# Centred gate weights in a named constant, and the statistics of the attention output rows in per-quarter buffers

A Trainium2 kernel in raw Bass, reviewed for correctness before it was run.

## The reference

~~~python
import numpy as np
import jax
import jax.numpy as jnp
def _softmax(x, axis=-1):
    return jax.nn.softmax(x, axis=axis)
def _gelu(x):
    return jax.nn.gelu(x, approximate=True)
def _silu(x):
    return jax.nn.silu(x)
def _sigmoid(x):
    return jax.nn.sigmoid(x)
def _layernorm(x, axis=-1, eps=1e-05):
    m = jnp.mean(x, axis=axis, keepdims=True)
    v = jnp.var(x, axis=axis, keepdims=True)
    return (x - m) / jnp.sqrt(v + eps)
def _scatter_add(tgt, idx, src, axis=0):
    return tgt.at[idx].add(src)
def _segment_sum(src, seg, n):
    return jax.ops.segment_sum(src, seg, n)
kernel_name = 'mk_macaron_d1_jaxref_r4_1d1b89'
def setup_inputs(seed: int=0):
    np.random.seed(seed)
    _w = jnp.asarray
    def _L0_attn_setup():
        import jax, jax.numpy as jnp
        import numpy as np
        from jax import lax
        B, S, D, F = (2, 1024, 256, 1024)
        LN_EPS = 1e-06
        def _layer_norm(x, scale, bias):
            mu = jnp.mean(x, axis=-1, keepdims=True)
            var = jnp.mean(jnp.square(x - mu), axis=-1, keepdims=True)
            return (x - mu) * lax.rsqrt(var + LN_EPS) * scale + bias
        def _gate_loop(q, k, v, a):
            kv = (k * v).astype(jnp.complex64)
            def comb(e1, e2):
                a1, x1 = e1
                a2, x2 = e2
                return (a1 * a2, a2 * x1 + x2)
            _, h = lax.associative_scan(comb, (a, kv), axis=1)
            return q.astype(jnp.complex64) * h
        key = jax.random.key(seed)
        ks = jax.random.split(key, 12)
        sd = 1.0 / np.sqrt(D)
        sf = 1.0 / np.sqrt(F)
        return {'x': jax.random.normal(ks[0], (B, S, D), jnp.float32), 'Wq': jax.random.normal(ks[1], (D, D), jnp.float32) * sd, 'Wk': jax.random.normal(ks[2], (D, D), jnp.float32) * sd, 'Wv': jax.random.normal(ks[3], (D, D), jnp.float32) * sd, 'Wa': jax.random.normal(ks[4], (D, 2 * D), jnp.float32) * sd, 'Wg': jax.random.normal(ks[5], (D, D), jnp.float32) * sd, 'Wo': jax.random.normal(ks[6], (D, D), jnp.float32) * sd, 'ln1_scale': jnp.ones((D,), jnp.float32), 'ln1_bias': jnp.zeros((D,), jnp.float32), 'W1': jax.random.normal(ks[7], (D, F), jnp.float32) * sd, 'b1': jax.random.normal(ks[8], (F,), jnp.float32) * 1e-06, 'W2': jax.random.normal(ks[9], (F, D), jnp.float32) * sf, 'b2': jax.random.normal(ks[10], (D,), jnp.float32) * 1e-06, 'ln2_scale': jnp.ones((D,), jnp.float32), 'ln2_bias': jnp.zeros((D,), jnp.float32)}
    _L0_attn_in = _L0_attn_setup()
    def _L0_ffn_setup():
        import jax, jax.numpy as jnp
        import numpy as np
        NUM_EXPERTS = 8
        CAPACITY = 160
        key = jax.random.key(seed)
        ks = jax.random.split(key, 5)
        D, E, F = (256, NUM_EXPERTS, 1024)
        inputs = jax.random.normal(ks[0], (2, 512, D), dtype=jnp.float32)
        gate_w = jax.random.normal(ks[1], (D, E), dtype=jnp.float32) * 0.02
        gate_b = jnp.zeros((E,), dtype=jnp.float32)
        w1 = jax.random.normal(ks[2], (E, D, F), dtype=jnp.float32) * 0.02
        b1 = jnp.zeros((E, F), dtype=jnp.float32)
        w2 = jax.random.normal(ks[3], (E, F, D), dtype=jnp.float32) * 0.02
        b2 = jnp.zeros((E, D), dtype=jnp.float32)
        return {'inputs': inputs, 'gate_w': gate_w, 'gate_b': gate_b, 'w1': w1, 'b1': b1, 'w2': w2, 'b2': b2}
    _L0_ffn_in = _L0_ffn_setup()
    _d = {'L0_attn_x': _L0_attn_in['x'], 'L0_attn_Wq': _L0_attn_in['Wq'], 'L0_attn_Wk': _L0_attn_in['Wk'], 'L0_attn_Wv': _L0_attn_in['Wv'], 'L0_attn_Wa': _L0_attn_in['Wa'], 'L0_attn_Wg': _L0_attn_in['Wg'], 'L0_attn_Wo': _L0_attn_in['Wo'], 'L0_attn_ln1_scale': _L0_attn_in['ln1_scale'], 'L0_attn_ln1_bias': _L0_attn_in['ln1_bias'], 'L0_attn_W1': _L0_attn_in['W1'], 'L0_attn_b1': _L0_attn_in['b1'], 'L0_attn_W2': _L0_attn_in['W2'], 'L0_attn_b2': _L0_attn_in['b2'], 'L0_attn_ln2_scale': _L0_attn_in['ln2_scale'], 'L0_attn_ln2_bias': _L0_attn_in['ln2_bias'], 'L0_ffn_gate_w': _L0_ffn_in['gate_w'], 'L0_ffn_gate_b': _L0_ffn_in['gate_b'], 'L0_ffn_w1': _L0_ffn_in['w1'], 'L0_ffn_b1': _L0_ffn_in['b1'], 'L0_ffn_w2': _L0_ffn_in['w2'], 'L0_ffn_b2': _L0_ffn_in['b2']}
    _x0 = _d['L0_attn_x']
    _d['L0_attn_x'] = jax.random.normal(jax.random.fold_in(jax.random.key(seed), 1), (4, 1024, 256), dtype=_x0.dtype)
    del _x0
    return _d
def reference(L0_attn_x, L0_attn_Wq, L0_attn_Wk, L0_attn_Wv, L0_attn_Wa, L0_attn_Wg, L0_attn_Wo, L0_attn_ln1_scale, L0_attn_ln1_bias, L0_attn_W1, L0_attn_b1, L0_attn_W2, L0_attn_b2, L0_attn_ln2_scale, L0_attn_ln2_bias, L0_ffn_gate_w, L0_ffn_gate_b, L0_ffn_w1, L0_ffn_b1, L0_ffn_w2, L0_ffn_b2):
    def _L0_attn_ref(x, Wq, Wk, Wv, Wa, Wg, Wo, ln1_scale, ln1_bias, W1, b1, W2, b2, ln2_scale, ln2_bias):
        import jax, jax.numpy as jnp
        import numpy as np
        from jax import lax
        B, S, D, F = (2, 1024, 256, 1024)
        LN_EPS = 1e-06
        def _layer_norm(x, scale, bias):
            mu = jnp.mean(x, axis=-1, keepdims=True)
            var = jnp.mean(jnp.square(x - mu), axis=-1, keepdims=True)
            return (x - mu) * lax.rsqrt(var + LN_EPS) * scale + bias
        def _gate_loop(q, k, v, a):
            kv = (k * v).astype(jnp.complex64)
            def comb(e1, e2):
                a1, x1 = e1
                a2, x2 = e2
                return (a1 * a2, a2 * x1 + x2)
            _, h = lax.associative_scan(comb, (a, kv), axis=1)
            return q.astype(jnp.complex64) * h
        q = x @ Wq
        k = x @ Wk
        v = x @ Wv
        a = x @ Wa
        a_real, a_imag = jnp.split(a, 2, axis=-1)
        a_c = a_real + 1j * a_imag
        magnitude = jnp.abs(a_c)
        phase = jnp.angle(a_c)
        a_c = jax.nn.sigmoid(magnitude).astype(jnp.complex64) * jnp.exp(1j * phase)
        g = x.astype(jnp.complex64) @ Wg.astype(jnp.complex64)
        y = _gate_loop(q, k, v, a_c)
        y = y * (g * jax.nn.sigmoid(g))
        y = y @ Wo.astype(jnp.complex64)
        y = y.real
        y = _layer_norm(y + x, ln1_scale, ln1_bias)
        h = jax.nn.gelu(y @ W1 + b1)
        out = h @ W2 + b2
        out = _layer_norm(out + y, ln2_scale, ln2_bias)
        return out
    def _L0_ffn_ref(inputs, gate_w, gate_b, w1, b1, w2, b2):
        import jax, jax.numpy as jnp
        import numpy as np
        NUM_EXPERTS = 8
        CAPACITY = 160
        D = inputs.shape[-1]
        tokens = inputs.reshape(-1, D)
        logits = tokens @ gate_w + gate_b
        probs = jax.nn.softmax(logits, axis=-1)
        expert_idx = jnp.argmax(probs, axis=-1)
        mask1 = jax.nn.one_hot(expert_idx, NUM_EXPERTS, dtype=jnp.float32)
        pos = jnp.sum(jnp.cumsum(mask1, axis=0) * mask1, axis=-1) - 1.0
        pos = pos.astype(jnp.int32)
        keep = (pos < CAPACITY).astype(jnp.float32)
        gate_prob = jnp.sum(probs * mask1, axis=-1)
        pos_oh = jax.nn.one_hot(pos, CAPACITY, dtype=jnp.float32)
        sec_mask = mask1[:, :, None] * pos_oh[:, None, :] * keep[:, None, None]
        combine_weights = sec_mask * gate_prob[:, None, None]
        dispatch = jnp.einsum('nec,nd->ecd', sec_mask, tokens)
        h = jax.nn.gelu(jnp.einsum('ecd,edf->ecf', dispatch, w1) + b1[:, None, :])
        expert_out = jnp.einsum('ecf,efd->ecd', h, w2) + b2[:, None, :]
        out = jnp.einsum('nec,ecd->nd', combine_weights, expert_out)
        return out.reshape(inputs.shape)
    x = L0_attn_x
    x = x + 0.5 * _L0_ffn_ref(_layernorm(x, axis=-1), L0_ffn_gate_w, L0_ffn_gate_b, L0_ffn_w1, L0_ffn_b1, L0_ffn_w2, L0_ffn_b2)
    x = x + _L0_attn_ref(_layernorm(x, axis=-1), L0_attn_Wq, L0_attn_Wk, L0_attn_Wv, L0_attn_Wa, L0_attn_Wg, L0_attn_Wo, L0_attn_ln1_scale, L0_attn_ln1_bias, L0_attn_W1, L0_attn_b1, L0_attn_W2, L0_attn_b2, L0_attn_ln2_scale, L0_attn_ln2_bias)
    x = x + 0.5 * _L0_ffn_ref(_layernorm(x, axis=-1), L0_ffn_gate_w, L0_ffn_gate_b, L0_ffn_w1, L0_ffn_b1, L0_ffn_w2, L0_ffn_b2)
    return x
_drawn_inputs = setup_inputs
def setup_inputs(seed=0):
    import zlib
    import numpy as np
    out = dict(_drawn_inputs(seed))
    spreads = {'L0_attn_ln1_scale': (1.0, 0.2),
     'L0_attn_ln1_bias': (0.0, 0.1),
     'L0_attn_ln2_scale': (1.0, 0.2),
     'L0_attn_ln2_bias': (0.0, 0.1),
     'L0_ffn_gate_b': (0.0, 0.768),
     'L0_ffn_b1': (0.0, 0.8),
     'L0_ffn_b2': (0.0, 0.8)}
    factors = {'L0_attn_b1': 8.0,
     'L0_attn_b2': 8.0,
     'L0_ffn_gate_w': 4.526,
     'L0_ffn_w1': 5.902,
     'L0_ffn_w2': 5.551}
    for name, (base, spread) in spreads.items():
        noise = np.random.default_rng([zlib.crc32(name.encode()), seed]).standard_normal(out[name].shape)
        drawn = base * np.exp(spread * noise) if base else spread * noise
        out[name] = jnp.asarray(drawn.astype(out[name].dtype))
    for name, factor in factors.items():
        out[name] = (out[name] * factor).astype(out[name].dtype)
    return out
~~~

## The kernel before

This version passed the check below.

Parts that the change does not touch are left out, as marked.

~~~python
from contextlib import ExitStack
import concourse.bass as bass
from concourse import mybir
F32 = mybir.dt.float32
F32R = mybir.dt.float32r
BF16 = mybir.dt.bfloat16
I32 = mybir.dt.int32
ALU = mybir.AluOpType
ACT = mybir.ActivationFunctionType
AX = mybir.AxisListType.X
P = 128
BATCH, SEQ, D, F = 4, 1024, 256, 1024
N = BATCH * SEQ
NE, CAP = 8, 160
SLOTS = NE * CAP
KD, KF = D // P, F // P
NT = N // P
BT = 512
JT = BT // P
NB = N // BT
XB = 2
FIRST_FULL, LAST_FULL = 3, 5
W1_PIECES = (6, 7)
RB = 4
ST = SLOTS // P
TURN_IN = (range(0, 2), range(2, 5), range(5, ST))
ROUTES = (((0, NT // 2), (NT // 2, NT)), ((0, NT),))
NPART = 9
CT = NT // 2
GE = 4
NG = NE // GE
GT = GE * CAP // P
GS = GE * CAP
QT = 2
QW = QT * P
RE, IM, KK, VV, GG, QQ = range(6)
NPR = 6
WE = KD * F + KF * D
TWO_PI = 6.2831845
HALF_PI = 1.5707963
TURN = 0.15915494309189535
SIGN = -2147483648
TINY = 1e-30
LN_EPS, LN_EPS_IN = 1e-6, 1e-5
BIG = 8192.0
FIRST_STEPS = (
# ... lines 47 to 83 left out
STEPS = (
# ... lines 85 to 101 left out
LAST_STEPS = (
# ... lines 103 to 160 left out
class Chain:
    def __init__(self, eng, sem):
        self.eng, self.sem, self.base, self.n = eng, sem, 0, 0
    def step(self, ins):
        ins.then_inc(self.sem, 1)
        self.n += 1
        return self.n
    def after(self, n=None):
        n = self.n if n is None else n
        self.eng.wait_ge(self.sem, self.base + n)
    def link(self, ins):
        self.step(ins)
        self.after()
class Block:
# ... lines 175 to 179 left out
    def plus(self, k):
        return Block(self.i, self.c + k)
class Semaphores:
    def __init__(self, nc):
        self.nc, self.all = nc, []
    def new(self, name):
        self.all.append(self.nc.alloc_semaphore(name=name))
        return self.all[-1]
    def __enter__(self):
        return self
    def __exit__(self, *_):
        self.nc.all_engine_barrier()
        self.nc.clear_and_free_semaphores(self.all)
        self.nc.all_engine_barrier()
def norm_rows(nc, out, x, mean, rstd):
    return nc.vector.tensor_scalar(out, x, mean, rstd, ALU.subtract, ALU.mult)
def macaron_kernel(nc, x, wq, wk, wv, wa, wg, wo, ln1_s, ln1_b, w1, b1, w2, b2, ln2_s, ln2_b,
                   gate_w, gate_b, ew1, eb1, ew2, eb2, out):
    x_mid = nc.dram_tensor("x_mid", [N, D], F32, kind="Internal").ap()
    z_mid = nc.dram_tensor("z_mid", [N, D], F32, kind="Internal").ap()
    xf = x.rearrange("b s d -> (b s) d")
    outf = out.rearrange("b s d -> (b s) d")
    ctx = ExitStack()
    with ctx:
        def sb(name, shape, dt, c=ctx):
            return c.enter_context(nc.sbuf_tensor(name, shape, dt))
        cst = dict(
            ident=sb("ident", [P, P], F32),
            iota_p=sb("iota_p", [P, P, CT], BF16),
            before_m1=sb("before_m1", [P, P], BF16),
            ones=sb("ones", [P, P], F32), ones_h=sb("ones_h", [P, P], BF16),
            desc=sb("desc", [P, NE], F32),
            tile_no=sb("tile_no", [P, ST], F32),
            tok=sb("tok", [P, NT, 2], BF16),
            not_first={n: sb(f"not_first{n}", [P, NE, n], F32) for n in (NT // 2, NT)},
            mean_rstd=sb("mean_rstd", [P, NT, 2], F32),
            gate_w=sb("gate_w_sb", [P, KD, NE], F32), gate_b=sb("gate_b_sb", [P, NE], F32),
            eb=sb("eb", [NE * KF, P], F32), eb2r=sb("eb2r", [NE * KD, P], F32),
            b1t=sb("b1t", [P, NE * KF], F32), b2t=sb("b2t", [P, NE * KD], F32),
            eps_in=sb("eps_in", [P, ST], F32), eps_ln=sb("eps_ln", [P, ST], F32),
            minus_half=sb("minus_half", [P, ST], F32),
            logits=sb("logits", [P, NT, NE], F32),
            ln1s=sb("ln1s", [P, KD], F32), ln1b=sb("ln1b", [P, KD], F32), b1=sb("b1_t", [P, KF], F32),
        )
        w_in_h, w_in_l = sb("w_in_h", [P, KD, NPR * D], F32R), sb("w_in_l", [P, KD, NPR * D], F32R)
        wo_f = sb("wo_f", [P, KD, D], F32)
        w1_h, w1_l = sb("w1_h", [P, KD, F], F32R), sb("w1_l", [P, KD, F], F32R)
        w2_h, w2_l = sb("w2_h", [P, KF, D], F32R), sb("w2_l", [P, KF, D], F32R)
        ring0 = sb("ring0", [P, WE], F32)
        dense = dict(w_in_h=w_in_h, w_in_l=w_in_l, wo_f=wo_f, w1_h=w1_h, w1_l=w1_l,
                     w2_h=w2_h, w2_l=w2_l)
        dense_src = (wa, wk, wv, wg, wq, wo, w1, w2)
        bank = [ctx.enter_context(nc.psum_tensor(f"bank{k}", [P, 512], F32)) for k in range(8)]
        expert_half_step(nc, 0, xf, x_mid, xf, (ln1_s, ln1_b, b1), bank, cst, ring0, gate_w, gate_b, ew1, eb1,
                         ew2, eb2, dense, dense_src)
        attention(nc, x_mid, z_mid, outf, bank, cst, dense, ring0, ew1, ew2, w1, b2, ln1_b, ln2_s, ln2_b)
        expert_half_step(nc, 1, outf, outf, None, None, bank, cst, ring0, gate_w, gate_b, ew1, eb1, ew2, eb2, None,
                         None)
def expert_half_step(nc, turn, src, dst, copy_from, norms, bank, cst, ring0, gate_w, gate_b, ew1, eb1, ew2, eb2,
                     dense, dense_src):
    first = turn == 0
    with ExitStack() as ctx:
        sems = ctx.enter_context(Semaphores(nc))
        def sb(name, shape, dt):
            return ctx.enter_context(nc.sbuf_tensor(f"{name}_{turn}", shape, dt))
        def sem(name):
            return sems.new(f"{name}_{turn}")
        ring = [ring0] + [sb(f"ring{s}", [P, WE], F32) for s in range(1, GE)]
        xg = sb("xg", [P, ST, D], F32)
# ... lines 249 to 251 left out
        eot = sb("eot", [P, KD, GS], F32)
        xo = sb("xo", [P, GT, D], F32)
        hot = sb("hot", [P, NT // CT, P, CT], BF16)
        val_tok = sb("val_tok", [P, NT, 2, ST], BF16)
        val_row = xo[:].rearrange("p a d -> p (a d)")[:, 0:NT * 6 * ST // 2].bitcast(BF16).rearrange(
            "p (t v a) -> p t v a", v=6, a=ST)
        val_gate = sb("val_gate", [P, NT, 3, ST], BF16)
        part = sb("part", [P, NT, NPART], BF16)
        warm = sb("warm", [P, 2], F32)
        scratch = eot[:].rearrange("p k n -> p (k n)")
        shifted_l, exp_l, top_l, pos_l = [scratch[:, k * NT * NE:(k + 1) * NT * NE] for k in range(4)]
        mask, seen = sb("mask", [P, NT * NE], BF16), sb("seen", [P, NT * NE], BF16)
        top, best, base, pos, late, tile_f, total, prob = [sb(f"r1{k}", [P, NT], F32) for k in range(8)]
        row_f = sb("row_f", [P, NT], BF16)
        slot_i, tile_i = [sb(f"r1i{k}", [P, NT], I32) for k in range(2)]
        rest = [sb(f"rest{k}", [P, NT, 2], F32) for k in range(2)]
        grest = [sb(f"grest{k}", [P, NT], F32) for k in range(2)]
        hot_a = scratch[:, 4 * NT * NE:4 * NT * NE + NT * ST // 2].bitcast(BF16).rearrange("p (t a) -> p t a", a=ST)
        routes = ROUTES[turn]
# ... lines 271 to 367 left out
        def _(sp):
            if first:
                sp.dma_start(cst["gate_w"][:], gate_w.rearrange("(k p) e -> p k e", p=P)).then_inc(gp_in, 16)
                sp.dma_start(cst["gate_b"][:], gate_b.partition_broadcast(P)).then_inc(gp_in, 16)
                sp.dma_start(cst["eb"][:], eb1.rearrange("e (m p) -> (e m) p", p=P)).then_inc(gp_in, 16)
# ... lines 373 to 404 left out
        def _(pool):
            own = Chain(pool, gps)
            nc.gpsimd.memset(warm[:], 0.5).then_inc(warm_in, 1)
            if first:
# ... lines 409 to 415 left out
                for t in cst["not_first"].values():
                    own.step(nc.gpsimd.memset(t[:], 1.0))
                own.step(nc.gpsimd.memset(gate_wide[:], 0.0))
                own.step(nc.gpsimd.memset(cst["eps_in"][:], LN_EPS_IN))
                own.step(nc.gpsimd.memset(cst["eps_ln"][:], LN_EPS))
                own.step(nc.gpsimd.memset(cst["minus_half"][:], -0.5))
                put(cst["iota_p"][:], [[1, P], [0, CT]])
                put(cst["desc"][:], [[-1, NE]], base=NE)
                put(cst["tile_no"][:], [[1, ST]])
                put(cst["tok"][:, :, 0], [[P, NT]])
                put(cst["tok"][:, :, 1], [[0, NT]], rows=1)
                own.after()
                own.step(nc.gpsimd.affine_select(out=cst["ident"][:], in_=cst["ident"][:], compare_op=ALU.not_equal,
# ... lines 429 to 435 left out
                for n in range(NB):
                    rs = cst["mean_rstd"][:, n * JT:(n + 1) * JT, 1]
                    pool.wait_ge(var_ready, n + 1)
                    own.link(nc.gpsimd.tensor_tensor(rs, rs, cst["eps_in"][:, 0:JT], ALU.add))
                    nc.gpsimd.tensor_tensor(rs, rs, cst["minus_half"][:, 0:JT], ALU.pow).then_inc(rstd_ready, 1)
            pool.wait_ge(idx_ready, 1)
# ... lines 442 to 446 left out
                pool.wait_ge(copied, 16)
            pool.wait_ge(idx_s_ready, 1)
            for a in range(ST):
                pool.wait_ge(xo_ready, a + 1)
                nc.gpsimd.indirect_dma_start(
                    out=dst, out_offset=bass.IndirectOffsetOnAxis(ap=idx_s[:, a:a + 1], axis=0),
                    in_=xo[:, a % GT, :], in_offset=None, bounds_check=N - 1,
                    oob_is_err=False).then_inc(scattered[a % GT], 16)
            for k in range(GT):
                pool.wait_ge(scattered[k], 16 * NG)
        @block.vector
        def _(v):
            own = Chain(v, dve)
            V = nc.vector
            if first:
                v.wait_ge(made, 1)
                v.wait_ge(bt_ready, 1)
                own.step(V.tensor_copy(cst["b1t"][:], bank[4][:, 0:NE * KF]))
                V.tensor_copy(cst["b2t"][:], bank[4][:, NE * KF:NE * (KF + KD)]).then_inc(bt_done, 1)
                v.wait_ge(sum_ready, 1)
                zeros = NB // 2 * NE - NE
                V.scalar_tensor_tensor(gate_wide[:, :, zeros:zeros + NE],
                                       bank[5][:, 0:NE].unsqueeze(1).to_broadcast([P, KD, NE]), -1.0 / D,
                                       cst["gate_w"][:], ALU.mult, ALU.add).then_inc(gate_ready, 1)
            def row_stats(n):
                v.wait_ge(x_in[n % RB], 16 * (n // RB) + 16)
                at = n % 2 * JT
                for t in range(JT):
                    own.step(V.bn_stats(st[:, at + t, :], xc[n % RB][:, t, :]))
                own.after()
                for t in range(JT):
                    ins = V.bn_aggr(cst["mean_rstd"][:, n * JT + t, :], st[:, at + t, :])
                    if t < JT - 1:
                        own.step(ins)
                ins.then_inc(var_ready, 1)
            def small(c, nt):
                return cst[c][:].unsqueeze(1).to_broadcast([P, nt, NE])
            def over(t, nt):
                return t.unsqueeze(1).to_broadcast([P, NE, nt])
            def row_logits(b, ts):
                nb = len(range(*ts)) // JT
                v.wait_ge(rstd_ready, ts[1] // JT)
                v.wait_ge(back_ready, b + 1)
                lg = cst["logits"][:, slice(*ts), :]
                rs = cst["mean_rstd"][:, slice(*ts), 1].rearrange("p (n j) -> p n j", j=JT)
                own.link(V.tensor_tensor(
                    lg.rearrange("p (n j) e -> p n j e", j=JT),
                    bank[7][:, b * P:(b + 1) * P].rearrange("p (j n e) -> p n j e", j=JT, e=NE),
                    rs.unsqueeze(3).to_broadcast([P, nb, JT, NE]), ALU.mult))
                own.link(V.tensor_tensor(lg, lg, small("gate_b", nb * JT), ALU.add))
            def choose(b, ts):
                c, nt = slice(*ts), ts[1] - ts[0]
                lg = cst["logits"][:, c, :]
                own.link(V.reduce_max(top[:, c], lg, AX))
                V.tensor_tensor(by_expert(shifted_l, ts), lg.rearrange("p t e -> p e t"), over(top[:, c], nt),
                                ALU.subtract).then_inc(shifted, 1)
                v.wait_ge(shifted, b + 1)
                own.link(V.scalar_tensor_tensor(by_expert(top_l, ts), by_expert(shifted_l, ts), 0.0,
                                                cst["desc"][:].unsqueeze(2).to_broadcast([P, NE, nt]), ALU.is_equal,
                                                ALU.mult))
                own.link(V.reduce_max(best[:, c], by_tile(top_l, ts), AX))
                own.link(V.tensor_tensor(by_expert(mask, ts), by_expert(top_l, ts), over(best[:, c], nt), ALU.is_equal))
                e = slice(ts[0] * NE, ts[1] * NE)
                V.tensor_tensor_scan(seen[:, e], cst["not_first"][nt][:].rearrange("p e t -> p (e t)"), mask[:, e], 0.0, ALU.mult,
                                     ALU.add).then_inc(seen_ready, 1)
                own.step(V.tensor_scalar(base[:, c], best[:, c], -float(CAP), float(NE * CAP), ALU.mult, ALU.add))
            def place(b, ts):
                c, nt = slice(*ts), ts[1] - ts[0]
                v.wait_ge(count_ready, b + 1)
                own.link(V.tensor_tensor(by_expert(pos_l, ts), by_expert(mask, ts), by_expert(bank[3], ts), ALU.mult))
                own.link(V.reduce_sum(pos[:, c], by_tile(pos_l, ts), AX))
                own.step(V.tensor_scalar(late[:, c], pos[:, c], float(CAP), BIG, ALU.is_ge, ALU.mult))
                own.link(V.tensor_tensor(slot_i[:, c], pos[:, c], base[:, c], ALU.add))
                own.link(V.tensor_scalar(tile_i[:, c], slot_i[:, c], 7, None, ALU.logical_shift_right))
                own.step(V.tensor_tensor(tile_f[:, c], tile_i[:, c], late[:, c], ALU.add))
                own.link(V.scalar_tensor_tensor(row_f[:, c], tile_i[:, c], -float(P), slot_i[:, c], ALU.mult, ALU.add))
                own.link(V.tensor_tensor(hot_a[:, c, :], cst["tile_no"][:].unsqueeze(1).to_broadcast([P, nt, ST]),
                                         tile_f[:, c].unsqueeze(2).to_broadcast([P, nt, ST]), ALU.is_equal))
                own.step(V.tensor_tensor(val_tok[:, c, :, :], hot_a[:, c, :].unsqueeze(2).to_broadcast([P, nt, 2, ST]),
# ... lines 526 to 545 left out
            def gate_split():
# ... lines 547 to 551 left out
                three_parts([part[:, :, 6 + k] for k in range(3)], prob[:], [r[:] for r in grest])
                val_parts(val_gate, (0, NT), slice(6, 9)).then_inc(gate_val, 1)
            last = len(routes) - 1
            if first:
                v.wait_ge(gate_ready, 1)
                for n in range(NB - 1):
                    row_stats(n)
# ... lines 559 to 561 left out
            for b, ts in enumerate(routes):
# ... lines 563 to 572 left out
                for t in range(*ts, CT):
                    val_parts(val_row, (t, t + CT), slice(0, 6)).then_inc(row_val, 1)
            v.wait_ge(rows_listed, 1)
            own.link(V.reduce_sum(mr[:], bank[0][:, 0:6 * ST].rearrange("p (q k a) -> p a q k", k=3, a=ST),
# ... lines 577 to 591 left out
            own.after()
            V.tensor_tensor(idx_s[:], ids[:], empty[:], ALU.add).then_inc(idx_s_ready, 1)
            if first:
                v.wait_ge(wo_in, 16)
# ... lines 596 to 613 left out
            for a in range(ST):
# ... lines 615 to 617 left out
                V.scalar_tensor_tensor(xo[:, a % GT, :], bank[6 + a % 2][:, 0:D], gate[:, a:a + 1], xg[:, a, :],
                                       ALU.mult, ALU.add).then_inc(xo_ready, 1)
        @block.scalar
        def _(act):
            S = nc.scalar
# ... lines 623 to 662 left out
        def _(pe):
            T = nc.tensor
            ident = cst["ident"]
            if first:
# ... lines 667 to 675 left out
                def row_turn(n):
# ... lines 677 to 679 left out
                    if n == 1:
                        pe.wait_ge(gate_ready, 1)
                    for d in range(KD):
                        for j in range(JT):
# ... lines 684 to 801 left out
def attention(nc, x_mid, z_mid, outf, bank, cst, dense, ring0, ew1, ew2, w1, b2, ln1_b, ln2_s, ln2_b):
    with ExitStack() as ctx:
        sems = ctx.enter_context(Semaphores(nc))
        def sb(name, shape, dt=F32):
            return ctx.enter_context(nc.sbuf_tensor(name, shape, dt))
# ... lines 807 to 825 left out
        ht_h, ht_l = sb("ht_h", [P, KF, QW], F32R), sb("ht_l", [P, KF, QW], F32R)
        xo = sb("xq", [P, QT, D])
        x3 = sb("x3", [P, QT, D])
        x3t = sb("x3t", [P, KD, QW])
        b1_t = cst["b1"]
# ... lines 831 to 837 left out
        spare, spare_v = sb("spare", [P, 3]), sb("spare_w", [P, 1])
        stz, stq = sb("stz", [P, JT, 6]), [sb(f"stq{k}", [P, QT, 6]) for k in range(3)]
        mvz, rsz, shz = sb("mvz", [P, JT, 2]), sb("rsz", [P, JT]), sb("shz", [P, JT])
        shq = [sb(f"shq{k}", [P, QT]) for k in range(2)]
        mvq = [sb(f"mvq{k}", [P, QT, 2]) for k in range(3)]
        rsq = [sb(f"rsq{k}", [P, QT]) for k in range(3)]
        proj = bank[0:2]
        upb = bank[2:4]
# ... lines 846 to 854 left out
        o_stored = sem("o_stored")
        zvar, zrstd, z_ready, zh_ready = sem("zvar"), sem("zrstd"), sem("z_ready"), sem("zh_ready")
        proj_ready = [sem(f"proj_ready{k}") for k in range(2)]
        proj_read = [sem(f"proj_read{k}") for k in range(2)]
        squares, m2_ready, rho, im_used = sem("squares"), sem("m2_ready"), sem("rho"), sem("im_used")
        den_done, inverted, t_done = sem("den_done"), sem("inverted"), sem("t_done")
        angle, phi, rounded, frac, trig = sem("angle"), sem("phi"), sem("rounded"), sem("frac"), sem("trig")
        gate_done, rotated = sem("gate_done"), sem("rotated")
        half_ready, ygf, ygh, yg_done = sem("half_ready"), sem("ygf"), sem("ygh"), sem("yg_done")
        wo_ready, o_attn_read = sem("wo_ready"), sem("o_attn_read")
        var = [sem(f"var{k}") for k in range(3)]
        rstd = [sem(f"rstd{k}") for k in range(3)]
        n_ready, nt_ready, yf_ready, yt_ready = sem("n_ready"), sem("nt_ready"), sem("yf_ready"), sem("yt_ready")
        up_ready = [sem(f"upq_ready{k}") for k in range(2)]
        gelu_done = [sem(f"geluq_done{k}") for k in range(2)]
        h_split, down_ready, o_ffn_read = sem("h_split"), sem("downq_ready"), sem("o_ffn_read")
        xb_ready, x_ready, x3_ready = sem("xb_ready"), sem("x_ready"), sem("x3_ready")
        x3t_ready, x3t_done, lgq_ready, lgq_done = sem("x3t_ready"), sem("x3t_done"), sem("lgq_ready"), sem("lgq_done")
        def wait(eng, s, value):
            if not isinstance(value, int) or value > 0:
                eng.wait_ge(s, value)
        def tiles(b, q):
            return slice(b.n * JT + q * QT, b.n * JT + (q + 1) * QT)
        def is_first(b):
            return isinstance(b.i, int) and b.c == 0
        def run(eng, do, own, per):
            for k, name, j in FIRST_STEPS:
                if name in do:
                    at = Block(0, k)
                    do[name](at, j)
            for n in range(FIRST_FULL, LAST_FULL):
                for k, name, j in STEPS:
                    if name in do:
                        at = Block(0, n + k)
                        do[name](at, j)
            for k, name, j in LAST_STEPS:
                if name in do:
                    at = Block(0, NB + k)
                    do[name](at, j)
        block = ctx.enter_context(nc.Block())
        @block.sync
        def _(sp):
            def load_z(b, j):
                rows = x_mid[bass.ds(b.n * BT, BT), :].rearrange("(j p) d -> p j d", p=P)
# ... lines 899 to 925 left out
        def _(pool):
            G = nc.gpsimd
# ... lines 928 to 935 left out
            G.memset(rsz[:], 0.0).then_inc(par_ready, 1)
            def power(rs, mv, eps, n, done, shift=None):
                own.step(G.tensor_tensor(rs[:], mv[:, :, 1], cst[eps][:, 0:n], ALU.add))
                if shift is not None:
                    own.step(G.tensor_tensor(shift[:], mv[:, :, 0], minus_one[:, 0:n], ALU.mult))
                own.after()
                ins = G.tensor_tensor(rs[:], rs[:], cst["minus_half"][:, 0:n], ALU.pow)
                if shift is not None:
                    own.link(ins)
                    ins = G.tensor_tensor(shift[:], shift[:], rs[:], ALU.mult)
                ins.then_inc(done, 1)
            def z_stats(b, j):
                pool.wait_ge(zvar, b.n + 1)
                power(rsz, mvz, "eps_in", JT, zrstd, shz)
            def z_norm(b, j):
                rows = z_mid[bass.ds(b.n * BT, BT), :].rearrange("(j p) d -> p j d", p=P)
                pool.wait_ge(z_ready, b.n + 1)
                pool.dma_start(rows, zb[b.par][:]).then_inc(z_stored[b.par], 16)
            def mix_stats(b, q):
                pool.wait_ge(var[0], 2 * b.n + (q + 1))
                power(rsq[0], mvq[0], "eps_ln", QT, rstd[0], shq[0])
            def mix_norm(b, q):
                if is_first(b):
                    pool.wait_ge(par_in, 16 * 6)
                pool.wait_ge(xr_in[q], b.n * 16 + 16)
                G.tensor_tensor(xr[q][:], xr[q][:], ln2b_b[:].unsqueeze(1).to_broadcast([P, QT, D]),
                                ALU.add).then_inc(xb_ready, 1)
            def out_stats(b, q):
                pool.wait_ge(var[1], 2 * b.n + (q + 1))
                power(rsq[1], mvq[1], "eps_ln", QT, rstd[1])
            def out_norm(b, q):
                rows = outf[bass.ds(b.n * BT + q * QW, QW), :].rearrange("(j p) d -> p j d", p=P)
                pool.wait_ge(x_ready, 2 * b.n + (q + 1))
                pool.dma_start(rows, xo[:]).then_inc(o_stored, 16)
                pool.wait_ge(var[2], 2 * b.n + (q + 1))
                power(cst["mean_rstd"][:, tiles(b, q), 1], cst["mean_rstd"][:, tiles(b, q), :], "eps_in", QT, rstd[2], shq[1])
            run(pool, dict(z_stats=z_stats, z_norm=z_norm, mix_stats=mix_stats, mix_norm=mix_norm,
                           out_stats=out_stats, out_norm=out_norm), own, 2 * (3 + 2 * (3 + 1 + 3)))
            pool.wait_ge(o_stored, 16 * 2 * NB)
            for k in range(2):
                pool.wait_ge(z_stored[k], 16 * NB // 2)
        @block.vector
        def _(v):
            V = nc.vector
            own = Chain(v, dve)
            v.wait_ge(par_ready, 1)
            def stats(src, st, mv, n, done):
                for t in range(n):
                    own.step(V.bn_stats(st[:, t, :], src(t)))
                own.after()
                V.memset(spare_v[:], 0.0)
                for t in range(n):
                    ins = V.bn_aggr(mv[:, t, :], st[:, t, :])
                    if t < n - 1:
                        own.step(ins)
                ins.then_inc(done, 1)
            def z_stats(b, j):
                v.wait_ge(z_in[b.par], b.turn * 16 + 16)
                wait(v, zrstd, b.n)
                stats(lambda t: zb[b.par][:, t, :], stz, mvz, JT, zvar)
            def z_low(b, j):
                if is_first(b):
                    v.wait_ge(par_in, 16 * 6)
                    own.step(V.tensor_tensor(b2_raw[0:1, :], b2_raw[0:1, :], ln1b_raw[0:1, :], ALU.add))
                    own.link(V.tensor_tensor(b2_raw[32:33, :], b2_raw[32:33, :], ln1b_raw[32:33, :], ALU.add))
                    for k in range(KD):
                        own.step(V.tensor_scalar(scale_f[:, k, :], ident[:], cst["ln1s"][:, k:k + 1], None, ALU.mult))
                    own.after()
                    own.link(V.tensor_copy(scale_h[:], scale_f[:]))
                    own.step(V.tensor_tensor(scale_l[:], scale_f[:], scale_h[:].bitcast(F32), ALU.subtract))
                    own.step(V.tensor_copy(b2_hl[0:1, :], b2_raw[0:1, :]))
                    own.link(V.tensor_copy(b2_up[32:33, :], b2_raw[32:33, :]))
                    own.link(V.tensor_tensor(b2_hl[32:33, :], b2_raw[32:33, :], b2_up[32:33, :].bitcast(F32),
                                             ALU.subtract))
                for k in range(KD):
# ... lines 1011 to 1028 left out
            def size(b, j):
                for h in range(KD):
                    v.wait_ge(squares, b.n * 2 + (h + 1))
                    V.tensor_tensor(ta[:, h, :], ta[:, h, :], tb[:, h, :], ALU.add).then_inc(m2_ready, 1)
                own.step(V.tensor_scalar(bits(tc[:]), bits(re[:]), ~SIGN, None, ALU.bitwise_and))
                own.step(V.scalar_tensor_tensor(bits(im[:]), bits(re[:]), SIGN, bits(im[:]), ALU.bitwise_and,
                                                ALU.bitwise_xor))
            def denominator(b, j):
                own.after()
                for h in range(KD):
                    v.wait_ge(rho, b.n * 2 + (h + 1))
                    V.tensor_tensor(tc[:, h, :], tc[:, h, :], ta[:, h, :], ALU.add).then_inc(den_done, 1)
            def tangent(b, h):
                v.wait_ge(inverted, b.n * 2 + (h + 1))
# ... lines 1043 to 1047 left out
            def phase(b, j):
                for h in range(KD):
                    first = 0.0 if b.par == 0 else carry[:, h, 0:1]
                    v.wait_ge(angle, b.n * 2 + (h + 1))
                    V.tensor_tensor_scan(td[:, h, :], tb[:, h, :], tb[:, h, :], first, ALU.add,
                                         ALU.add).then_inc(phi, 1)
            def whole(b, j):
                for h in range(KD):
# ... lines 1056 to 1088 left out
            def gated(b, part):
                k, g = kv[b.par], qg[b.par]
                if part == 0:
                    own.after()
                    V.tensor_tensor(k[:], k[:], ta[:], ALU.add).then_inc(rotated, 1)
                    v.wait_ge(rotated, b.n + 1)
                    wait(v, wo_ready, b.n * 2)
                    V.tensor_tensor(yo[:], k[:], g[:], ALU.mult).then_inc(yg_done, 2)
            def mix_stats(b, q):
                quarter_no = b.n * 2 + q
                if is_first(b) and q == 0:
                    v.wait_ge(b1_ready, 1)
                    V.tensor_tensor(b1_t[:], b1_t[:], o_ffn[:, 0:KF], ALU.add).then_inc(b1_done, 1)
                v.wait_ge(wo_ready, quarter_no + 1)
                v.wait_ge(zr_in[q], b.n * 16 + 16)
                wait(v, nt_ready, quarter_no)
                V.tensor_tensor(vn[:], o_attn[:].rearrange("p (t d) -> p t d", t=QT), zr[q][:],
                                ALU.add).then_inc(o_attn_read, 1)
                v.wait_ge(o_attn_read, quarter_no + 1)
                wait(v, rstd[0], quarter_no)
                stats(lambda t: vn[:, t, :], stq[0], mvq[0], QT, var[0])
            def mix_split(b, q):
                quarter_no = b.n * 2 + q
# ... lines 1112 to 1115 left out
            def split(b, j):
                q, m = divmod(j, KF // 2)
                v.wait_ge(gelu_done[m % 2], b.n * 4 + (2 * q + m // 2 + 1))
                pair = slice(2 * m, 2 * m + 2)
                V.tensor_tensor(ht_l[:, pair, :], hf[m % 2][:], ht_h[:, pair, :].bitcast(F32),
                                ALU.subtract).then_inc(h_split, 1)
            def out_stats(b, q):
                quarter_no = b.n * 2 + q
                o = o_ffn[:].rearrange("p (t d) -> p t d", t=QT)
                v.wait_ge(down_ready, quarter_no + 1)
                stats(lambda t: o[:, t, :], stq[1], mvq[1], QT, var[1])
                v.wait_ge(var[1], quarter_no + 1)
                wait(v, o_stored, quarter_no * 16)
                wait(v, x3_ready, quarter_no)
                for t in range(QT):
                    ins = V.scalar_tensor_tensor(xo[:, t, :], o[:, t, :], mvq[1][:, t, 0:1], ln2s_b[:],
                                                 ALU.subtract, ALU.mult)
                    if t < QT - 1:
                        own.step(ins)
                ins.then_inc(o_ffn_read, 1)
            def out_norm(b, q):
                quarter_no = b.n * 2 + q
                v.wait_ge(o_ffn_read, quarter_no + 1)
                v.wait_ge(rstd[1], quarter_no + 1)
                v.wait_ge(xb_ready, quarter_no + 1)
                for t in range(QT):
                    ins = V.scalar_tensor_tensor(xo[:, t, :], xo[:, t, :], rsq[1][:, t:t + 1], xr[q][:, t, :],
                                                 ALU.mult, ALU.add)
                    if t < QT - 1:
                        own.step(ins)
                ins.then_inc(x_ready, 1)
                v.wait_ge(x_ready, quarter_no + 1)
                wait(v, rstd[2], quarter_no)
                stats(lambda t: xo[:, t, :], stq[2], cst["mean_rstd"][:, tiles(b, q), :], QT, var[2])
            def logits(b, q):
                v.wait_ge(lgq_ready, b.n * 2 + (q + 1))
                V.tensor_tensor(cst["logits"][:, bass.ds(b.n * JT + q * QT, QT), :],
                                turn_x[:, 0:QT * NE].rearrange("p (t e) -> p t e", e=NE),
                                cst["gate_b"][:].unsqueeze(1).to_broadcast([P, QT, NE]), ALU.add).then_inc(lgq_done, 1)
            per_block = (2 * JT - 1) + 10 * KD
            per_quarter = (2 * QT - 1) + (3 * QT - 2) + (3 * QT - 2)
            run(v, dict(z_stats=z_stats, z_low=z_low, fold=fold, size=size,
                        denominator=denominator, tangent=tangent, phase=phase, turns=whole, gate=gate,
                        turned_back=turned_back, scan=scan, rotate=rotate, gated=gated, mix_stats=mix_stats, mix_split=mix_split,
                        split=split, out_stats=out_stats, out_norm=out_norm, logits=logits),
                own, 2 * (per_block + 2 * per_quarter) + 3)
        @block.scalar
        def _(act):
            S = nc.scalar
            own = Chain(act, actc)
            act.wait_ge(par_ready, 1)
            def norm_rows_act(out, x, rs, shift, n, done):
                for t in range(n):
                    ins = S.activation(out[:, t, :], x[:, t, :], ACT.Identity, scale=rs[:, t:t + 1],
                                       bias=shift[:, t:t + 1])
                    if t < n - 1:
                        own.step(ins)
                ins.then_inc(done, 1)
            def z_norm(b, j):
                act.wait_ge(zrstd, b.n + 1)
                norm_rows_act(zb[b.par], zb[b.par], rsz, shz, JT, z_ready)
            def mix_norm(b, q):
                act.wait_ge(rstd[0], b.n * 2 + (q + 1))
                norm_rows_act(vn, vn, rsq[0], shq[0], QT, n_ready)
            def next_norm(b, q):
                act.wait_ge(rstd[2], b.n * 2 + (q + 1))
                wait(act, x3t_ready, b.n * 2 + q)
                norm_rows_act(x3, xo, cst["mean_rstd"][:, tiles(b, q), 1], shq[1], QT, x3_ready)
            def z_turn(b, j):
                for k in range(KD):
                    act.wait_ge(proj_ready[k], b.n * 7 + 1)
                    S.activation(zt_h[:, k, :], proj[k][:], ACT.Copy).then_inc(zh_ready, 1)
            def read(b, j):
                h, i = divmod(j, 3)
                k, g = kv[b.par][:, h, :], qg[b.par][:, h, :]
                later = b.c > 0 or not isinstance(b.i, int)
                at = b.n * 7 + (1 + 3 * h + i + 1)
                act.wait_ge(proj_ready[0], at)
                if i == 0:
                    if later:
                        wait(act, gate_done, b.n)
                    S.activation(re[:, h, :], proj[0][:], ACT.Copy).then_inc(proj_read[0], 1)
                    act.wait_ge(proj_ready[1], at)
                    if later:
                        wait(act, im_used, b.n * 2 + (h - 1))
                    S.activation(im[:, h, :], proj[1][:], ACT.Copy).then_inc(proj_read[1], 1)
                if i == 1:
                    if b.c > 1 or not isinstance(b.i, int):
                        wait(act, yg_done, b.n * 2 + (h - 3))
# ... lines 1205 to 1271 left out
        def _(pe):
            T = nc.tensor
# ... lines 1274 to 1347 left out
[:, m, c], ht_l[:, m, c]), (w2_h[:, m, :], w2_l[:, m, :]), m == 0, False)
# ... lines 1349 to 1355 left out
            def next_turn(b, q):
                quarter_no = b.n * 2 + q
                pe.wait_ge(x3_ready, quarter_no + 1)
                wait(pe, lgq_done, quarter_no)
                for k in range(KD):
# ... lines 1361 to 1373 left out
_INS = ["L0_attn_x", "L0_attn_Wq", "L0_attn_Wk", "L0_attn_Wv", "L0_attn_Wa", "L0_attn_Wg", "L0_attn_Wo",
# ... lines 1375 to 1377 left out
def kernel(**inputs):
# ... lines 1379 to 1383 left out
    for name in _INS:
        a = np.ascontiguousarray(inputs[name])
        arrays[f"in_{name}"] = a
        args.append(nc.dram_tensor(f"in_{name}", a.shape, mybir.dt.from_np(a.dtype), kind="ExternalInput").ap())
    args.append(nc.dram_tensor("out_0", (BATCH, SEQ, D), F32, kind="ExternalOutput").ap())
# ... lines 1389 to 1392 left out
~~~

## The change

The centred gate matrix is first formed in a compact constant, `gate_c`, and then copied into its place in the zero-padded `gate_wide`. In the attention stage, the mean, variance and reciprocal deviation of each finished quarter of rows go to the small buffers `mvq[2]` and `rsq[2]`, as the other two layer norms already do with their own pairs. The Pool, Vector and Scalar engines use these buffers to normalise the rows for the next router, so the `tiles` helper is no longer needed.

~~~diff
--- before.py
+++ after.py
@@ -211,9 +211,9 @@
             desc=sb("desc", [P, NE], F32),
             tile_no=sb("tile_no", [P, ST], F32),
             tok=sb("tok", [P, NT, 2], BF16),
             not_first={n: sb(f"not_first{n}", [P, NE, n], F32) for n in (NT // 2, NT)},
-            mean_rstd=sb("mean_rstd", [P, NT, 2], F32),
+            mean_rstd=sb("mean_rstd", [P, NT, 2], F32), gate_c=sb("gate_c", [P, KD, NE], F32),
             gate_w=sb("gate_w_sb", [P, KD, NE], F32), gate_b=sb("gate_b_sb", [P, NE], F32),
             eb=sb("eb", [NE * KF, P], F32), eb2r=sb("eb2r", [NE * KD, P], F32),
             b1t=sb("b1t", [P, NE * KF], F32), b2t=sb("b2t", [P, NE * KD], F32),
             eps_in=sb("eps_in", [P, ST], F32), eps_ln=sb("eps_ln", [P, ST], F32),
@@ -464,11 +464,11 @@
                 own.step(V.tensor_copy(cst["b1t"][:], bank[4][:, 0:NE * KF]))
                 V.tensor_copy(cst["b2t"][:], bank[4][:, NE * KF:NE * (KF + KD)]).then_inc(bt_done, 1)
                 v.wait_ge(sum_ready, 1)
                 zeros = NB // 2 * NE - NE
-                V.scalar_tensor_tensor(gate_wide[:, :, zeros:zeros + NE],
-                                       bank[5][:, 0:NE].unsqueeze(1).to_broadcast([P, KD, NE]), -1.0 / D,
-                                       cst["gate_w"][:], ALU.mult, ALU.add).then_inc(gate_ready, 1)
+                own.link(V.scalar_tensor_tensor(cst["gate_c"][:], bank[5][:, 0:NE].unsqueeze(1).to_broadcast([P, KD, NE]),
+                                                -1.0 / D, cst["gate_w"][:], ALU.mult, ALU.add))
+                V.tensor_copy(gate_wide[:, :, zeros:zeros + NE], cst["gate_c"][:]).then_inc(gate_ready, 1)
             def row_stats(n):
                 v.wait_ge(x_in[n % RB], 16 * (n // RB) + 16)
                 at = n % 2 * JT
                 for t in range(JT):
@@ -872,10 +872,8 @@
         x3t_ready, x3t_done, lgq_ready, lgq_done = sem("x3t_ready"), sem("x3t_done"), sem("lgq_ready"), sem("lgq_done")
         def wait(eng, s, value):
             if not isinstance(value, int) or value > 0:
                 eng.wait_ge(s, value)
-        def tiles(b, q):
-            return slice(b.n * JT + q * QT, b.n * JT + (q + 1) * QT)
         def is_first(b):
             return isinstance(b.i, int) and b.c == 0
         def run(eng, do, own, per):
             for k, name, j in FIRST_STEPS:
@@ -967,9 +965,9 @@
                 rows = outf[bass.ds(b.n * BT + q * QW, QW), :].rearrange("(j p) d -> p j d", p=P)
                 pool.wait_ge(x_ready, 2 * b.n + (q + 1))
                 pool.dma_start(rows, xo[:]).then_inc(o_stored, 16)
                 pool.wait_ge(var[2], 2 * b.n + (q + 1))
-                power(cst["mean_rstd"][:, tiles(b, q), 1], cst["mean_rstd"][:, tiles(b, q), :], "eps_in", QT, rstd[2], shq[1])
+                power(rsq[2], mvq[2], "eps_in", QT, rstd[2], shq[1])
             run(pool, dict(z_stats=z_stats, z_norm=z_norm, mix_stats=mix_stats, mix_norm=mix_norm,
                            out_stats=out_stats, out_norm=out_norm), own, 2 * (3 + 2 * (3 + 1 + 3)))
             pool.wait_ge(o_stored, 16 * 2 * NB)
             for k in range(2):
@@ -1145,9 +1143,9 @@
                         own.step(ins)
                 ins.then_inc(x_ready, 1)
                 v.wait_ge(x_ready, quarter_no + 1)
                 wait(v, rstd[2], quarter_no)
-                stats(lambda t: xo[:, t, :], stq[2], cst["mean_rstd"][:, tiles(b, q), :], QT, var[2])
+                stats(lambda t: xo[:, t, :], stq[2], mvq[2], QT, var[2])
             def logits(b, q):
                 v.wait_ge(lgq_ready, b.n * 2 + (q + 1))
                 V.tensor_tensor(cst["logits"][:, bass.ds(b.n * JT + q * QT, QT), :],
                                 turn_x[:, 0:QT * NE].rearrange("p (t e) -> p t e", e=NE),
@@ -1179,9 +1177,9 @@
                 norm_rows_act(vn, vn, rsq[0], shq[0], QT, n_ready)
             def next_norm(b, q):
                 act.wait_ge(rstd[2], b.n * 2 + (q + 1))
                 wait(act, x3t_ready, b.n * 2 + q)
-                norm_rows_act(x3, xo, cst["mean_rstd"][:, tiles(b, q), 1], shq[1], QT, x3_ready)
+                norm_rows_act(x3, xo, rsq[2], shq[1], QT, x3_ready)
             def z_turn(b, j):
                 for k in range(KD):
                     act.wait_ge(proj_ready[k], b.n * 7 + 1)
                     S.activation(zt_h[:, k, :], proj[k][:], ACT.Copy).then_inc(zh_ready, 1)
~~~

## The check

The check is the build for the chip, then a run in the instruction-level simulator with its race detector on. The run must end, and the outputs must be finite and agree with the reference within bounds. The ways it can end:

A. it passes
B. a data race: two accesses to the same memory (SBUF, PSUM or DRAM) that nothing orders, a PSUM bank conflict among them
C. a semaphore race: a wait that different increments can meet, or an increment or clear that is not ordered with a wait and can change what the wait sees
D. deadlock or hang: instructions wait on each other for ever, whether the build finds the cycle, the simulator stops, or the run times out
E. NaN or inf turns up in an output or on the way
F. wrong values: finite, but they differ from the reference by more than the check allows
G. a read of memory that was never written or still holds another tile's data, or an access out of bounds
H. the build refuses the kernel: no space, an operand or instruction that the hardware rules do not allow, or a check of the builder such as low-precision accumulation
I. the chip stops the program with an error

## The review, before the run

**`gate_c`.** One Vector instruction writes it from `bank[5]` and `gate_w`, and the next reads it. `own.link(...)` increments the chain semaphore and waits for it between the two. The Trainium skill's page "VectorE: DVE Perf Modes" says a same-engine read after write needs such a wait. The chain counts in Python, so one more link shifts nothing. `gate_ready` is now on the copy, the last writer of `gate_wide`. Shapes match, [P, KD, NE] on both sides. No visible line reads `gate_c` again. It costs 64 bytes per partition; space looks tight, since `val_row` and `scratch` are aliased into other buffers, but 64 bytes is little.

**`mvq[2]`.** It exists already (`for k in range(3)`).
- Vector writes it in `out_norm` after `wait(v, rstd[2], quarter_no)`, so Pool has finished `power` for every earlier quarter.
- Pool reads it after `pool.wait_ge(var[2], 2 * b.n + (q + 1))`.
- Each quarter increments `var[2]` and `rstd[2]` once, 16 times in all. Safe.

**`rsq[2]`.** This was a separate slice per quarter and is now one buffer, so write-after-read matters.
- Pool writes quarter n after `var[2]` reaches n+1.
- Before that, Vector passed `wait(v, x3_ready, quarter_no)` in `out_stats`, so `next_norm` of quarter n-1 has finished on Scalar.
- `shq[1]` was already a single buffer under exactly this order, in the version that passed.
- Scalar reads after `rstd[2]`. There is no race and no new wait that could deadlock.

**Shapes in `power` and `norm_rows_act`.** `rs[:]`, `mv[:, :, 1]` and `rs[:, t:t + 1]` work as they do for index 0. The removed `tiles` has no other visible use.

**`cst["mean_rstd"]`, the least trusted place.** The old attention code wrote each quarter's mean and reciprocal deviation into this array, which lives in the outer context. The new code writes nothing there. What remains is turn 0: `row_stats` writes it, called under `if first:`, and so is Pool's `rs = cst["mean_rstd"][:, n * JT:(n + 1) * JT, 1]`.

Turn 1 still needs these values:
- It gathers rows of `outf`. Pool stored them from `xo`, which is not normalised; `next_norm` writes only `x3`, for the logits.
- The loop over `routes` calls `val_parts(val_row, (t, t + CT), slice(0, 6))` in both turns.
- `mr` is then reduced from `bank[0][:, 0:6 * ST]`, two quantities of three bf16 parts each, without a test of `first`.
- `rest`, of shape [P, NT, 2], has the shape for splitting `mean_rstd`. The split itself is in lines left out, but no other visible per-token source of mean and deviation exists for turn 1.

So turn 1 would list the right tokens, because `cst["logits"]` is still filled from a correctly normalised `x3`, but would normalise the gathered rows with statistics of the original input. These are finite and initialised, and the semaphores are satisfied, so neither NaN nor a race report follows.

**Size of the error.** Input rows are standard normal, so the stale deviation factor is near 1. The attention stage adds a layer-normed term of variance about 1, positively related to x. Row variance becomes 2 to 3, and the right factor is about 0.6 to 0.7. The second expert step therefore sees inputs about 1.5 times too large. Up to 1280 of 4096 rows pass through it, and 0.5 × gate × expert output is a few tenths, so errors of order 0.1 reach about a third of the output rows. Rounding tolerance would not absorb that.

Chances: A 4%, B 2%, C 1%, D 1%, E 1%, F 87%, G 1%, H 3%, I 0%.

Forecast: F

## The result

The version gave wrong values.

~~~text
output 0 (4, 1024, 256): relative error 3.715e-01 (under 2e-2 is asked for); farthest at (0, 209, 104): -32.104454040527344 for -15.125490188598633
~~~

## The repair

A later version passed the same check. Against the failing version:

~~~diff
--- before.py
+++ after.py
@@ -867,18 +867,20 @@
         n_ready, nt_ready, yf_ready, yt_ready = sem("n_ready"), sem("nt_ready"), sem("yf_ready"), sem("yt_ready")
         up_ready = [sem(f"upq_ready{k}") for k in range(2)]
         gelu_done = [sem(f"geluq_done{k}") for k in range(2)]
         h_split, down_ready, o_ffn_read = sem("h_split"), sem("downq_ready"), sem("o_ffn_read")
         xb_ready, x_ready, x3_ready = sem("xb_ready"), sem("x_ready"), sem("x3_ready")
         x3t_ready, x3t_done, lgq_ready, lgq_done = sem("x3t_ready"), sem("x3t_done"), sem("lgq_ready"), sem("lgq_done")
         def wait(eng, s, value):
             if not isinstance(value, int) or value > 0:
                 eng.wait_ge(s, value)
+        def tiles(b, q):
+            return slice(b.n * JT + q * QT, b.n * JT + (q + 1) * QT)
         def is_first(b):
             return isinstance(b.i, int) and b.c == 0
         def run(eng, do, own, per):
             for k, name, j in FIRST_STEPS:
                 if name in do:
                     at = Block(0, k)
                     do[name](at, j)
             for n in range(FIRST_FULL, LAST_FULL):
                 for k, name, j in STEPS:
@@ -960,19 +962,19 @@
                                 ALU.add).then_inc(xb_ready, 1)
             def out_stats(b, q):
                 pool.wait_ge(var[1], 2 * b.n + (q + 1))
                 power(rsq[1], mvq[1], "eps_ln", QT, rstd[1])
             def out_norm(b, q):
                 rows = outf[bass.ds(b.n * BT + q * QW, QW), :].rearrange("(j p) d -> p j d", p=P)
                 pool.wait_ge(x_ready, 2 * b.n + (q + 1))
                 pool.dma_start(rows, xo[:]).then_inc(o_stored, 16)
                 pool.wait_ge(var[2], 2 * b.n + (q + 1))
-                power(rsq[2], mvq[2], "eps_in", QT, rstd[2], shq[1])
+                power(cst["mean_rstd"][:, tiles(b, q), 1], cst["mean_rstd"][:, tiles(b, q), :], "eps_in", QT, rstd[2], shq[1])
             run(pool, dict(z_stats=z_stats, z_norm=z_norm, mix_stats=mix_stats, mix_norm=mix_norm,
                            out_stats=out_stats, out_norm=out_norm), own, 2 * (3 + 2 * (3 + 1 + 3)))
             pool.wait_ge(o_stored, 16 * 2 * NB)
             for k in range(2):
                 pool.wait_ge(z_stored[k], 16 * NB // 2)
         @block.vector
         def _(v):
             V = nc.vector
             own = Chain(v, dve)
@@ -1138,19 +1140,19 @@
                 v.wait_ge(xb_ready, quarter_no + 1)
                 for t in range(QT):
                     ins = V.scalar_tensor_tensor(xo[:, t, :], xo[:, t, :], rsq[1][:, t:t + 1], xr[q][:, t, :],
                                                  ALU.mult, ALU.add)
                     if t < QT - 1:
                         own.step(ins)
                 ins.then_inc(x_ready, 1)
                 v.wait_ge(x_ready, quarter_no + 1)
                 wait(v, rstd[2], quarter_no)
-                stats(lambda t: xo[:, t, :], stq[2], mvq[2], QT, var[2])
+                stats(lambda t: xo[:, t, :], stq[2], cst["mean_rstd"][:, tiles(b, q), :], QT, var[2])
             def logits(b, q):
                 v.wait_ge(lgq_ready, b.n * 2 + (q + 1))
                 V.tensor_tensor(cst["logits"][:, bass.ds(b.n * JT + q * QT, QT), :],
                                 turn_x[:, 0:QT * NE].rearrange("p (t e) -> p t e", e=NE),
                                 cst["gate_b"][:].unsqueeze(1).to_broadcast([P, QT, NE]), ALU.add).then_inc(lgq_done, 1)
             per_block = (2 * JT - 1) + 10 * KD
             per_quarter = (2 * QT - 1) + (3 * QT - 2) + (3 * QT - 2)
             run(v, dict(z_stats=z_stats, z_low=z_low, fold=fold, size=size,
                         denominator=denominator, tangent=tangent, phase=phase, turns=whole, gate=gate,
@@ -1172,19 +1174,19 @@
             def z_norm(b, j):
                 act.wait_ge(zrstd, b.n + 1)
                 norm_rows_act(zb[b.par], zb[b.par], rsz, shz, JT, z_ready)
             def mix_norm(b, q):
                 act.wait_ge(rstd[0], b.n * 2 + (q + 1))
                 norm_rows_act(vn, vn, rsq[0], shq[0], QT, n_ready)
             def next_norm(b, q):
                 act.wait_ge(rstd[2], b.n * 2 + (q + 1))
                 wait(act, x3t_ready, b.n * 2 + q)
-                norm_rows_act(x3, xo, rsq[2], shq[1], QT, x3_ready)
+                norm_rows_act(x3, xo, cst["mean_rstd"][:, tiles(b, q), 1], shq[1], QT, x3_ready)
             def z_turn(b, j):
                 for k in range(KD):
                     act.wait_ge(proj_ready[k], b.n * 7 + 1)
                     S.activation(zt_h[:, k, :], proj[k][:], ACT.Copy).then_inc(zh_ready, 1)
             def read(b, j):
                 h, i = divmod(j, 3)
                 k, g = kv[b.par][:, h, :], qg[b.par][:, h, :]
                 later = b.c > 0 or not isinstance(b.i, int)
                 at = b.n * 7 + (1 + 3 * h + i + 1)
~~~

## Which parts matter

Each of these was run through the same check:

- only the part of the repair at lines 876 to 876 (from `def is_first(b):`) of the failing version: gave wrong values, as before
- the repair without its part at lines 969 to 969 (from `power(rsq[2], mvq[2], "eps_in", QT, rstd[2], shq[1])`) of the failing version: read memory that it had not written, or went out of bounds ("RuntimeError: Attempt to read data for sbuf tensor mvq2 (id: 140) accessed memory that's potentially conflicting with /   - xc2_0 (line 244, ")
- the repair without its part at lines 1147 to 1147 (from `stats(lambda t: xo[:, t, :], stq[2], mvq[2], QT, var[2])`) of the failing version: gave wrong values, as before
- the repair without its part at lines 1181 to 1181 (from `norm_rows_act(x3, xo, rsq[2], shq[1], QT, x3_ready)`) of the failing version: read memory that it had not written, or went out of bounds ("RuntimeError: Attempt to read data for sbuf tensor rsq2 (id: 143) accessed memory that's potentially conflicting with /   - xc2_0 (line 244, ")

## Why

**The fault.** `cst["mean_rstd"]` lives in the kernel's outer context and carries data from one stage to the next. For each token it holds the mean and reciprocal deviation of the row that an expert half step will normalise. Turn 0 fills it in `row_stats` and in Pool's `rs = cst["mean_rstd"][:, n * JT:(n + 1) * JT, 1]` block; the printed call of `row_stats` and that block stand under `if first:`.

Before the change, the attention stage refilled it quarter by quarter. Vector wrote mean and variance through `stats(..., cst["mean_rstd"][:, tiles(b, q), :], QT, var[2])`. Pool then turned the variance into the reciprocal deviation in place.

The change sends both to private buffers: `stats(lambda t: xo[:, t, :], stq[2], mvq[2], QT, var[2])` and `power(rsq[2], mvq[2], "eps_in", QT, rstd[2], shq[1])`. `next_norm` reads `rsq[2]` and `shq[1]`, so `x3` and the logits are normalised correctly. `cst["mean_rstd"]`, however, keeps the statistics of the original input.

**Order of events.**
- Turn 0 writes the array from `xf`.
- Attention stores new rows `xo` into `outf` and puts their statistics only in `mvq[2]`, `rsq[2]` and `shq[1]`, which the next quarter overwrites.
- Turn 1 gathers rows of `outf` and normalises them with the statistics listed for them, which belong to the turn-0 rows.

Everything is initialised, finite and ordered, so only the comparison objects. It reports relative error 3.715e-01 against 2e-2, farthest at (0, 209, 104), with -32.10 printed for -15.13.

The failing version and the passing one normalise `x3` with the same formulas. Apart from the buffers those formulas use, they differ only in whether `cst["mean_rstd"]` receives the results. Some later reader therefore uses it; no other printed line of the attention stage reads the array, which leaves turn 1.

**The repair.** It points three uses back at `cst["mean_rstd"]`: the writer on Vector, the read and write on Pool, and the read on Scalar. It also restores `tiles`. This cures the fault, because the array holds the finished rows' statistics again when attention ends. The runs of parts fit:
- Only `tiles`: wrong values as before, since nothing calls it. The three other parts need the name.
- Without the Pool part: Vector writes `cst["mean_rstd"]` but Pool reads `mvq[2]`, which nobody writes. The tool names `mvq2`.
- Without the Scalar part: Pool writes `cst["mean_rstd"]` but Scalar reads `rsq[2]`, never written. The tool names `rsq2`.
- Without the Vector part: new statistics go to `mvq[2]`, while Pool works on the array's turn-0 contents, whose second column is already a reciprocal deviation. Pool takes the power of that again, so both the array and `x3` are wrong. The printed result is wrong values, "as before"; no figure is given.

The three redirects are thus needed together. The `gate_c` lines are not in the repair, so the passing version contains them; they have nothing to do with the fault.

**Not settled.** The lines of turn 1 that split the array into `part` are left out, so the exact reader is not shown. How much of the error comes from the mean and how much from the deviation is not measured. Keeping `mvq[2]` and `rsq[2]` and also copying mean and reciprocal deviation into `cst["mean_rstd"]` each quarter, with the copy ordered before the next quarter overwrites them, should work too: not run.

## On a chip

Yes, a chip should give the same kind of wrong output, with no error, because the check reported no illegal or unordered instruction and the fault merely reads statistics of an earlier tensor. This rests on the code; no chip run is shown.

## The review in hindsight

The forecast was right, and the deciding step was asking who else depended on the array that lost its writer: "The new code writes nothing there. What remains is turn 0". It then tied turn 1 to the array through `val_row`, `mr` and the shape of `rest`, and said openly that the split itself was in lines left out.

The real flaw is the size estimate. "0.5 × gate × expert output is a few tenths" and "errors of order 0.1" were not computed from `setup_inputs`. That code multiplies `L0_ffn_w1` by 5.902 and `L0_ffn_w2` by 5.551 on a base of 0.02.

The weights then have spreads of about 0.118 and 0.111. With 256 normalised inputs, the products before the GELU have a spread near 1.9, and the 1024-term second product gives expert outputs of several units.

The estimate also let only the attention stage raise the row variance: "Row variance becomes 2 to 3". The first half step adds `0.5 * _L0_ffn_ref(...)` to the rows it routes, so the stale deviation of such a row can be further off. The farthest element differs by about 17. The conclusion survived because the error was underestimated, not overestimated.

## What to carry to other kernels

When a change moves a result from a long-lived buffer to a local one, list every reader of the old buffer, later stages included, before judging the local ordering safe. A buffer that an earlier stage filled can stay initialised and race-free when its refresh is dropped, so here only the comparison with the reference caught it. Writer and readers must also move together: in the part runs, leaving one behind gave either a read of unwritten memory or wrong values. Estimate the error from the actual input scales.
